# A change to a kernel

A Trainium2 kernel in raw Bass. Each change is traced through the code before it is run; then its result is given, and at the end why.

## The inputs

From the reference program:

~~~python
kernel_name = 'mk_perceiver_d1_seqx_r8_d3f6a2'
~~~

The reference program's inputs, by name, type and shape:

~~~text
x: float32 [1, 128, 512]
ctx_4096: float32 [1, 2048, 512]
mask_BxSxS2_ff0: float32 [1, 128, 2048]
L0_xattn_wq: float32 [512, 4096]
L0_xattn_wk: float32 [512, 1024]
L0_xattn_wv: float32 [512, 1024]
L0_xattn_wo: float32 [4096, 512]
L0_attn_in_proj_w: float32 [18560, 512]
L0_attn_conv_w: float32 [10240, 1, 4]
L0_attn_conv_b: float32 [10240]
L0_attn_dt_bias: float32 [128]
L0_attn_A_log: float32 [128]
L0_attn_D: float32 [128]
L0_attn_norm_weight: float32 [8192]
L0_attn_out_proj_w: float32 [512, 8192]
L0_ffn_weight_quantized: int32 [131072]
L0_ffn_weight_scales: float32 [512, 32]
L0_ffn_weight_zero_points: int32 [512, 32]
L0_ffn_bias: float32 [512]
~~~

## The kernel

This version passes the check below. Parts that the changes do not touch are left out, as marked.

~~~python
from contextlib import ExitStack
import numpy as np
import concourse.bass as bass
from concourse import mybir
F32 = mybir.dt.float32
F32R = mybir.dt.float32r
F16 = mybir.dt.float16
I32 = mybir.dt.int32
ALU = mybir.AluOpType
ACT = mybir.ActivationFunctionType
X_AXIS = mybir.AxisListType.X
P = 128
DM = 512
KC = DM // P
SK = 2048
KB = SK // 512
KT = SK // P
G = 8
HG = 4
# ... lines 20 to 31 left out
PAIRS = (slice(0, KC // 2), slice(KC // 2, KC))
HALF_STEPS = KT // 2
# ... lines 34 to 37 left out
SUM_STEPS = (1, 3)
LAST_SPREAD = 12
VALUE_TURN = 9
def at_least(eng, sem, count):
    if not isinstance(count, int) or count > 0:
        eng.wait_ge(sem, count)
def keep_wait_apart(eng):
    eng.nop(nofuse=True)
def build(nc, x, mask, ctx_t, rope_k_cos, rope_k_sin, rope_q_cos, rope_q_sin, wk, wv, wq, wo, w_dt, w_bc,
          w_hs, w_gate, w_out, conv_w, conv_b, dt_bias, a_log, d_skip, norm_w, q_packed, q_scale, q_zero,
          q_bias, out):
    with ExitStack() as whole:
        def sb(name, shape, dt=F32, scope=whole):
            return scope.enter_context(nc.sbuf_tensor(name, shape, dt))
        xres = sb("xres", [P, DM])
        for_q = ExitStack()
        qx_lo = sb("qx_lo", [P, KC, P], F32R, for_q)
        qx_hi = sb("qx_hi", [P, KC, P], F32R, for_q)
        for_q.close()
        xn = sb("xn", [P, DM])
        bias_bc = sb("bias_bc", [P, DM])
        xnT = sb("xnT", [P, KC, P])
        ident = sb("ident", [P, P])
        ones = sb("ones", [P, P])
        ones_r = sb("ones_r", [P, P], F32R)
        ident_r = sb("ident_r", [P, P], F32R)
        stats = sb("stats", [P, 2, 6])
        mean_var = sb("mean_var", [P, 2])
        var_eps = sb("var_eps", [P, 1])
        rstd = sb("rstd", [P, 1])
        half_neg = sb("half_neg", [P, 1])
        attn = ExitStack()
        ctx_hi = sb("ctx_hi", [P, KC, SK], F32R, attn)
        ctx_lo = sb("ctx_lo", [P, KC, SK], F32R, attn)
        k_hi = sb("k_hi", [P, SK], F32R, attn)
        k_lo = sb("k_lo", [P, SK], F32R, attn)
        v_hi = sb("v_hi", [P, KT, DH], F32R, attn)
        v_lo = sb("v_lo", [P, KT, DH], F32R, attn)
        cos_k = sb("cos_k", [P, SK], F32, attn)
        sin_k = sb("sin_k", [P, SK], F32, attn)
        under_mask = ExitStack()
        high_23 = sb("high_23", [P, 2, SK], F16, under_mask)
        under_mask.close()
        mask_sb = sb("mask_sb", [P, SK], F32, attn)
        under_parts = ExitStack()
        high_01 = sb("high_01", [P, 2, SK], F16, under_parts)
        under_parts.close()
        pt_hi_01 = sb("pt_hi_01", [P, 2, 512], F32R, attn)
        pt_lo_01 = sb("pt_lo_01", [P, 2, 512], F32R, attn)
        third = ExitStack()
# ... lines 88 to 91 left out
        third.close()
        to_turn = ExitStack()
        rope_a_r = sb("rope_a_r", [P, 2, 512], F32R, to_turn)
        rope_b_r = sb("rope_b_r", [P, 2, 512], F32R, to_turn)
        to_turn.close()
# ... lines 97 to 100 left out
        wqo_hi = sb("wqo_hi", [P, KC, 512], F32R, attn)
        under_weights = ExitStack()
        pt_hi_third = sb("pt_hi_third", [P, 512], F32R, under_weights)
        under_weights.close()
        wk_hi = sb("wk_hi", [P, KC, DH], F32R, attn)
        wv_hi = sb("wv_hi", [P, KC, DH], F32R, attn)
        arriving = ExitStack()
        wk_raw = sb("wk_raw", [P, KC, DH], F32, arriving)
        wv_raw = sb("wv_raw", [P, KC, DH], F32, arriving)
        wqo_raw = sb("wqo_raw", [P, KC, 512], F32, arriving)
        arriving.close()
        under_weights = ExitStack()
        pt_lo_third = sb("pt_lo_third", [P, 512], F32R, under_weights)
        under_weights.close()
        wk_lo = sb("wk_lo", [P, KC, DH], F32R, attn)
        wv_lo = sb("wv_lo", [P, KC, DH], F32R, attn)
        wqo_lo = sb("wqo_lo", [P, KC, 512], F32R, attn)
        pt_hi = [pt_hi_01[:, 0, :], pt_hi_01[:, 1, :], pt_hi_third[:, :]]
        pt_lo = [pt_lo_01[:, 0, :], pt_lo_01[:, 1, :], pt_lo_third[:, :]]
# ... lines 120 to 128 left out
        stage = ExitStack()
        ctx_raw = sb("ctx_raw", [P, KB, KC, 512], F32, stage)
        stage.close()
        output = ExitStack()
        attn_hi = sb("attn_hi", [P, HG, P], F32R, output)
        attn_lo = sb("attn_lo", [P, HG, P], F32R, output)
        output.close()
        turned = ExitStack()
        probs_r = sb("probs_r", [P, HG, SK], F32R, turned)
        turned.close()
        in_halves = ExitStack()
        halves = sb("halves", [P, HG, 2, SK], F16, in_halves)
        in_halves.close()
        probs = sb("probs", [P, HG, SK], F32, attn)
        attn.close()
        mam = ExitStack()
        arriving = ExitStack()
        w_gate_sb = sb("w_gate_sb", [P, 2, KC, 512], F32, arriving)
        arriving.close()
# ... lines 148 to 160 left out
        early = ExitStack()
        digits = sb("digits", [P, KC, DM // 2, 2], I32, early)
        early.close()
        early = ExitStack()
        levels = sb("levels", [P, KC, DM], F32, early)
        early.close()
        wT = sb("wT", [P, KC, DM], F32, mam)
        second_bc = ExitStack()
        w_bc_sb = sb("w_bc_sb", [P, 2, KC, 512], F32, second_bc)
        second_bc.close()
        w_out_lo = sb("w_out_lo", [P, 2, KC, 512], F32R, mam)
        weights = sb("weights", [P, KC, DM], F32, mam)
        last_y = ExitStack()
        y_last_hi = sb("y_last_hi", [P, 4, P], F32R, last_y)
        y_last_lo = sb("y_last_lo", [P, 4, P], F32R, last_y)
        last_y.close()
# ... lines 177 to 180 left out
        pre = ExitStack()
        bc_acc = sb("bc_acc", [P, 4 * BCC, P], F32, pre)
        bc_act = sb("bc_act", [P, 4 * BCC, P], F32, pre)
        pre.close()
# ... lines 185 to 194 left out
        to_turn = ExitStack()
        y_r = sb("y_r", [P, 2, 512], F32R, to_turn)
        to_turn.close()
        y = sb("y", [P, 2, 512], F32, mam)
        conv = sb("conv", [P, 2, 4, P], F32, mam)
        to_turn = ExitStack()
        hsT_r = sb("hsT_r", [P, 2, 4, P], F32R, to_turn)
        to_turn.close()
# ... lines 203 to 209 left out
        mam.close()
# ... lines 211 to 237 left out
        names = """consts_ready rounded_ready mask_in bias_in wk_in wv_in
            wq_in wo_in out_stored xres_half_added norm_stats norm_agg norm_eps norm_rstd xn_ready xnT_mm xnT_ready
            qx_hi_ready qx_lo_ready first_wq_hi first_wq_lo wq_hi_ready wq_lo_ready wo_hi_ready wo_lo_ready
            attn_hi_ready attn_lo_ready ctx_hi_ready ctx_lo_ready wk_hi_ready wk_lo_ready wv_hi_ready wv_lo_ready
            kproj_ready krope_mul krope_add k_hi_ready k_lo_ready qproj_ready qrope_mul qrope_add qT_mm qT_hi_ready
            qT_lo_ready vproj_ready v_copied vT_mm v_hi_ready v_lo_ready scores_ready scores_masked neg_max_ready
            probs_ready high_half_ready low_half_ready pv_step pT_mm pt_hi_ready pt_lo_ready pv_ready inv_sum_ready inv_hi_ready inv_lo_ready diag_ready
# ... lines 245 to 255 left out
        turned_high = [whole.enter_context(nc.semaphore(f"turned_high{i}")) for i in range(2)]
        turned_low = [whole.enter_context(nc.semaphore(f"turned_low{i}")) for i in range(2)]
# ... lines 258 to 262 left out
        def _(sp):
# ... lines 264 to 271 left out
            for i, two in enumerate(PAIRS):
                sp.dma_start(ctx_raw[:, 0, two, :], ctx_t[:, two, 0:512]).then_inc(first_ctx_in[i], 16)
            sp.dma_start(wqo_raw[:, :, :], wq[0]).then_inc(s["wq_in"], 16)
# ... lines 275 to 285 left out
            sp.wait_ge(s["qproj_ready"], 1)
            sp.dma_start(wqo_raw[:, :, :], wq[1]).then_inc(s["wq_in"], 16)
            sp.wait_ge(s["kproj_ready"], KB)
# ... lines 289 to 291 left out
            def turn_low(g, h):
                sp.wait_ge(s["low_half_ready"], HG * g + h + 1)
                keep_wait_apart(sp)
                sp.dma_start_transpose(halves[:, h, 1, :].rearrange("p (t q) -> p t q", q=P), halves[:, h, 0, :])\
                    .then_inc(turned_low[h % 2], 16)
            def turn_high(g, h):
                sp.wait_ge(turned_low[h % 2], 32 * g + 16 * (h // 2 + 1))
                keep_wait_apart(sp)
                sp.dma_start_transpose(halves[:, h, 0, :].rearrange("p (t q) -> p t q", q=P), high_half[h])\
                    .then_inc(turned_high[h // 2], 16)
            def reload_mask(g):
# ... lines 303 to 309 stand in the diff
                turn_high(g, 0)
                turn_high(g, 1)
            def turn_last_heads(g):
                turn_low(g, 2)
                turn_low(g, 3)
                turn_high(g, 2)
                turn_high(g, 3)
            with sp.Fori(2, G) as g:
                turn_first_heads(g - 2)
                turn_last_heads(g - 2)
                reload_mask(g - 2)
                sp.wait_ge(s["pv_step"], KT * (g - 1) - 1)
# ... lines 322 to 325 left out
                sp.dma_start(wqo_raw[:, :, :], wq[g]).then_inc(s["wq_in"], 16)
            turn_first_heads(G - 2)
            turn_last_heads(G - 2)
            reload_mask(G - 2)
            sp.wait_ge(s["oproj_ready"], HG * (G - 1))
            sp.dma_start(wqo_raw[:, :, :], wo[G - 1]).then_inc(s["wo_in"], 16)
# ... lines 332 to 334 left out
            sp.wait_ge(s["vproj_ready"], KB * G)
# ... lines 336 to 351 left out
            sp.wait_ge(s["scores_ready"], HG * KB * G)
# ... lines 353 to 390 left out
            for i, cols in enumerate(HALVES):
# ... lines 392 to 395 left out
        def _(pe):
# ... lines 397 to 400 left out
            def turn_identity(count, spare):
                for _ in range(count):
# ... lines 403 to 414 left out
            def project_k_block(g, b):
# ... lines 416 to 425 left out
                last.then_inc(s["kproj_ready"], 1)
            def project_q(g):
                if first_head(g):
                    pe.wait_ge(s["qx_lo_ready"], 1)
                for c in range(KC):
                    if first_head(g) and c == 0:
                        pe.wait_ge(s["first_wq_lo"], 1)
                    elif first_head(g) and c == 2:
                        pe.wait_ge(s["wq_lo_ready"], 1)
                    elif not first_head(g) and c % 2 == 0:
                        pe.wait_ge(s["wq_lo_ready"], 2 * g + c // 2)
                    last = pairs(oq_bank[:, :], qx_hi[:, c, :], qx_lo[:, c, :], wqo_hi[:, c, :], wqo_lo[:, c, :],
                                 c == 0, c == KC - 1)
                last.then_inc(s["qproj_ready"], 1)
# ... lines 440 to 486 left out
            def scores(g):
                pe.wait_ge(s["qT_lo_ready"], g + 1)
                for h in range(HG):
                    for b in range(KB):
                        j = KB * h + b
                        if h == 0:
                            if b in (0, KB - 1):
                                pe.wait_ge(s["xres_ready"], HG * g + 16 - HG + b // 3 + 1)
                            pe.wait_ge(s["k_lo_ready"], KB * g + b + 1)
# ... lines 496 to 498 left out
                        pairs(ring_a[b][:, :], qT_hi[:, h, :], qT_lo[:, h, :], k_hi[:, b * 512:(b + 1) * 512],
                              k_lo[:, b * 512:(b + 1) * 512], True, True).then_inc(s["scores_ready"], 1)
                    if h == 0:
                        transpose_v_block(g, KB - 1)
            def spread_inverse_sums(hi, lo):
                pe.matmul(oq_bank[:, :].rearrange("p (h t) -> p h t", h=HG), ones_r[:, :], hi, start=True, stop=False)
                pe.matmul(oq_bank[:, :].rearrange("p (h t) -> p h t", h=HG), ones_r[:, :], lo, start=False, stop=True)\
                    .then_inc(s["bcast_mm"], 1)
            def values(g, u):
                pair, step = u // HALF_STEPS, u % HALF_STEPS
                pe.wait_ge(s["pt_hi_ready"], KT * g + u + 1)
                pe.wait_ge(s["pt_lo_ready"], KT * g + u + 1)
                for j in range(2):
                    tile, cols = 2 * step + j, HALVES[j]
                    last = pairs(out_pair_bank[pair][:, 0:DM // 2], v_hi[:, tile, :], v_lo[:, tile, :],
                                 pt_hi[u % 3][:, cols], pt_lo[u % 3][:, cols], tile == 0, tile == KT - 1)
                last.then_inc(s["pv_step"], 1)
            def attend(g):
                project_v_block(g + 1, 1)
                project_v_block(g + 1, 2)
                for u in range(KT):
                    if u == HALF_STEPS:
                        pe.wait_ge(s["inverse_ready"], g + 1)
                    values(g, u)
                    if u == VALUE_TURN:
                        transpose_v_block(g + 1, 0)
                    if u == VALUE_TURN + 3:
                        transpose_v_block(g + 1, 1)
                project_v_block(g + 1, 3)
            def last_transpose(u):
                pair, tile = u // HALF_STEPS, 2 * (u % HALF_STEPS)
                if u == 0:
                    pe.wait_ge(s["probs_ready"], HG * (G - 1) + 2)
                    pe.wait_ge(s["v_lo_ready"], KB * G)
                elif u == HALF_STEPS:
                    pe.wait_ge(s["probs_ready"], HG * G - 1)
                    pe.wait_ge(s["last_exp"], KB)
                if u >= 2:
                    pe.wait_ge(s["pt_lo_ready"], KT * (G - 1) + u - 1)
                for j in range(4):
                    last = pe.transpose(ring_b[(u + 1) % 2][:, j * P:(j + 1) * P].bitcast(F32R),
                                        probs_r[:, 2 * pair + j % 2, (tile + j // 2) * P:(tile + j // 2 + 1) * P],
                                        ident_r[:, :])
                last.then_inc(s["pT_mm"], 1)
            def last_values(u):
                pair, step = u // HALF_STEPS, u % HALF_STEPS
                pe.wait_ge(s["pt_lo_ready"], KT * (G - 1) + u + 1)
                for j in range(2):
                    tile, cols = 2 * step + j, HALVES[j]
                    last = pairs(last_pv_bank[pair][:, 0:DM // 2], v_hi[:, tile, :], v_lo[:, tile, :],
                                 last_pt_hi[u % 3][:, cols], last_pt_lo[u % 3][:, cols], tile == 0,
                                 tile == KT - 1)
                if step == HALF_STEPS - 1:
                    last.then_inc(s["pv_ready"], 1)
            def last_project_out(pair, half):
                dst, cols = (oq_bank, bank[0])[half], HALVES[half]
                pe.wait_ge(s["attn_lo_ready"], 2 * (G - 1) + pair + 1)
                for h in (2 * pair, 2 * pair + 1):
                    last = pairs(dst[:, 0:DM // 2], attn_hi[:, h, :], attn_lo[:, h, :], wqo_hi[:, h, cols],
                                 wqo_lo[:, h, cols], h == 0, h == HG - 1)
                if pair == 1:
                    last.then_inc(s["half_mm"], 1)
            def attend_last():
                for u in range(KT):
                    if u == 2:
                        pe.wait_ge(s["scores_masked"], HG * KB * G - KB + 1)
# ... lines 565 to 572 left out
                last_values(KT - 2)
                pe.wait_ge(s["wo_lo_ready"], G)
                last_project_out(0, 0)
                last_values(KT - 1)
# ... lines 577 to 580 left out
            def project_out(g):
                pe.wait_ge(s["wo_lo_ready"], g + 1)
                pe.wait_ge(s["inverse_ready"], g + 1)
                for h in range(HG):
                    pe.wait_ge(s["attn_lo_ready"], 2 * g + h // 2 + 1)
                    pairs(head_out_bank[h][:, :], attn_hi[:, h, :], attn_lo[:, h, :], wqo_hi[:, h, :],
                          wqo_lo[:, h, :], True, True).then_inc(s["oproj_ready"], 1)
# ... lines 588 to 604 left out
            with pe.Fori(0, G - 1) as g:
# ... lines 606 to 610 left out
            scores(G - 1)
# ... lines 612 to 648 left out
            def last_out(i, half):
                n = CH // 2 - 1
                hi, lo = ((y_gT_hi, y_gT_lo), (y_last_hi, y_last_lo))[i]
# ... lines 652 to 655 left out
                for t in range(4):
                    pe.wait_ge(s["ygT_lo_ready"], 4 * (2 * n + i) + t + 1)
                    last = pairs(dst[:, 0:DM // 2], hi[:, t, :], lo[:, t, :], w_out_hi[:, i, t, cols],
# ... lines 659 to 739 left out
            for g in range(G):
# ... lines 741 to 758 left out
            pe.wait_ge(s["weights_ready"], 2)
            for c in range(KC):
                transpose_weights(c)
            transpose_norm(3)
            for dst, cols in zip((bank[5], bank[0]), HALVES):
                for c in range(KC):
                    pe.wait_ge(s["xnT_ready"], 2 + c // 2)
                    pe.wait_ge(s["wT_ready"], c + 1)
                    last = pe.matmul(dst[:, 0:DM // 2], xnT[:, c, :], wT[:, c, cols], start=c == 0, stop=c == KC - 1)
                last.then_inc(s["ffn_mm"], 1)
        @block.scalar
        def _(act):
# ... lines 771 to 779 stand in the diff
                               out_pair_bank[pair][:, 0:DM // 2], ACT.Copy).then_inc(s["attn_hi_ready"], 1)
            def q_high(g):
                act.wait_ge(s["qT_mm"], g + 1)
                act.activation(qT_hi[:, :, :].rearrange("p h t -> p (h t)"), ring_b[0][:, :], ACT.Copy)\
                    .then_inc(s["qT_hi_ready"], 1)
            def k_high(g, b):
                act.wait_ge(s["krope_add"], KB * g + b + 1)
                act.activation(k_hi[:, b * 512:(b + 1) * 512], rope_a[:, (b + 1) % 2, :], ACT.Copy)\
# ... lines 788 to 794 stand in the diff
                for h in range(HG):
                    act.wait_ge(s["neg_max_ready"], HG * g + h + 1)
                    act.activation(probs[:, h, :], probs[:, h, :], ACT.Exp, bias=neg_max[:, h:h + 1],
                                   accum_out=row_sum[:, h:h + 1]).then_inc(s["probs_ready"], 1)
                    act.wait_ge(s["probs_ready"], HG * g + h + 1)
                    if h == 2:
                        act.wait_ge(s["scores_masked"], HG * KB * (g + 1))
                    act.activation(high_half[h], probs[:, h, :], ACT.Copy, scale=HALF_SCALE)\
                        .then_inc(s["high_half_ready"], 1)
            def turned_high_parts(g):
                for u in range(KT):
                    pair, step = u // HALF_STEPS, u % HALF_STEPS
                    if step == 0:
                        act.wait_ge(turned_high[pair], 32 * (g + 1))
                    if u == 2:
                        act.wait_ge(s["kproj_ready"], KB * (g + 2))
                    if u >= 3:
                        act.wait_ge(s["pv_step"], KT * g + u - 2)
                    act.activation(pt_hi[u % 3].rearrange("p (t h q) -> p t h q", t=2, h=2),
                                   halves[:, 2 * pair:2 * pair + 2, 0, 2 * step * P:2 * (step + 1) * P]
                                   .rearrange("p h (t q) -> p t h q", t=2), ACT.Copy).then_inc(s["pt_hi_ready"], 1)
                    if u == SUM_STEPS[1]:
                        act.wait_ge(s["inv_sum_ready"], g + 1)
                        act.activation(inverse[:, :], inv_sum, ACT.Copy, scale=1.0 / HALF_SCALE)\
                            .then_inc(s["inverse_ready"], 1)
                    if u == 2:
                        k_high(g + 1, 2)
                    if u == 4:
                        v_copy(g + 1, 0)
                    if u == 7:
                        k_high(g + 1, 3)
                    if u == HALF_STEPS:
                        v_copy(g + 1, 1)
                    if u == HALF_STEPS + 2:
                        attn_high(g, 0)
                    if u == VALUE_TURN + 3:
                        v_high(g + 1, 0)
            def v_copy(g, b):
                act.wait_ge(s["vproj_ready"], KB * g + b + 1)
                act.wait_ge(s["krope_add"], KB * g + (KB - 1 if b == 0 else KB))
                if b >= 2:
                    act.wait_ge(s["vT_mm"], KB * g + b - 1)
                act.activation(rope_b[:, (b + 1) % 2, :], v_bank[b][:, :], ACT.Copy).then_inc(s["v_copied"], 1)
            def v_high(g, b):
                act.wait_ge(s["vT_mm"], KB * g + b + 1)
                act.activation(v_hi[:, 4 * b:4 * b + 4, :].rearrange("p t d -> p (t d)"), ring_b[b % 2][:, :],
                               ACT.Copy).then_inc(s["v_hi_ready"], 1)
# ... lines 842 to 853 left out
            def last_exps():
                for h in range(HG - 1):
                    act.wait_ge(s["neg_max_ready"], HG * (G - 1) + h + 1)
                    act.activation(probs[:, h, :], probs[:, h, :], ACT.Exp, bias=neg_max[:, h:h + 1],
                                   accum_out=row_sum[:, h:h + 1]).then_inc(s["probs_ready"], 1)
            def last_attn_high(pair):
                act.wait_ge(s["attn_out_ready"], pair + 1)
                act.activation(attn_hi[:, 2 * pair:2 * pair + 2, :].rearrange("p h t -> p (h t)"),
                               probs[:, 1, 256 * pair:256 * (pair + 1)], ACT.Copy).then_inc(s["attn_hi_ready"], 1)
            def last_pt_high():
                for u in range(KT):
                    if u == 2:
                        act.wait_ge(s["k_lo_ready"], KB * G)
                    if u % 2 == 1 and u // 2 < KB:
                        if u == 1:
                            act.wait_ge(s["neg_max_ready"], HG * G)
                        last_exp_block(u // 2)
                    act.wait_ge(s["pT_mm"], u + 1)
                    act.activation(last_pt_hi[u % 3], ring_b[(u + 1) % 2][:, :], ACT.Copy).then_inc(s["pt_hi_ready"], 1)
                    if u == LAST_SPREAD:
                        act.wait_ge(s["bcast_mm"], 1)
                        act.activation(probs[:, 2, 0:512], oq_bank[:, :], ACT.Copy).then_inc(s["bcast_ready"], 1)
                    if u == KT - 2:
                        last_attn_high(0)
            def ctx_high(b, pieces=slice(0, KC)):
                act.activation(ctx_hi[:, pieces, b * 512:(b + 1) * 512], ctx_raw[:, b, pieces, :], ACT.Copy)\
                    .then_inc(s["ctx_hi_ready"], 1)
            act.wait_ge(first_ctx_in[0], 16)
            ctx_high(0, PAIRS[0])
            act.wait_ge(s["xnT_mm"], 1)
            act.activation(qx_hi[:, :, :].rearrange("p c t -> p (c t)"), oq_bank[:, :], ACT.Copy)\
                .then_inc(s["qx_hi_ready"], 1)
            act.wait_ge(first_ctx_in[1], 16)
            ctx_high(0, PAIRS[1])
            act.wait_ge(s["wq_in"], 16)
            for two, done in zip(PAIRS, (s["first_wq_hi"], s["wq_hi_ready"])):
                act.activation(wqo_hi[:, two, :], wqo_raw[:, two, :], ACT.Copy).then_inc(done, 1)
            act.wait_ge(ctx_in[1], 16)
            ctx_high(1, PAIRS[0])
            ctx_high(1, PAIRS[1])
            def first_v_copy(b):
                act.wait_ge(s["vproj_ready"], b + 1)
                act.wait_ge(s["ctx_lo_ready"], 2 * b + 2)
                act.activation(first_v[b], first_v_bank[b][:, :], ACT.Copy).then_inc(s["v_copied"], 1)
            act.wait_ge(ctx_in[2], 16)
            ctx_high(2, PAIRS[0])
            ctx_high(2, PAIRS[1])
# ... lines 901 to 914 left out
            act.activation(rope_b[:, 0, :], first_v_bank[KB - 1][:, :], ACT.Copy).then_inc(s["v_copied"], 1)
            v_high(0, 2)
            with act.Fori(0, G - 1) as g:
# ... lines 918 to 923 left out
            v_high(G - 1, KB - 1)
# ... lines 925 to 928 left out
            act.activation(xnT[:, :, :].rearrange("p c t -> p (c t)"), oq_bank[:, :], ACT.Copy)\
                .then_inc(s["xnT_ready"], 1)
            act.wait_ge(s["xnT_ready"], 1)
            act.activation(xnT_hi[:, :, :], xnT[:, :, :], ACT.Copy).then_inc(s["xnT_hi_ready"], 1)
            act.wait_ge(s["small_in"], 112)
            act.activation(alog_bc[:, :], alog_bc[:, :], ACT.Exp).then_inc(s["neg_a"], 1)
            act.activation(same_step_bank[:, :].rearrange("p (h l) -> p h l", h=4),
                           ident[:, :].unsqueeze(1).broadcast_to([P, 4, P]), ACT.Copy).then_inc(s["same_step_ready"], 1)
# ... lines 937 to 940 left out
            for i in range(BCC):
# ... lines 942 to 950 left out
                if i == 2:
                    act.wait_ge(gate_in[0], 32)
                    act.activation(w_gate_hi[:, :, :], w_gate_sb[:, 0, :, :], ACT.Copy)\
# ... lines 954 to 959 left out
            def gate_high(n, i):
                act.wait_ge(gate_in[i], 16 * n + 32)
                act.activation(w_gate_hi[:, :, :], w_gate_sb[:, i, :, :], ACT.Copy).then_inc(s["gate_hi_ready"], 1)
            def out_high(n, i):
# ... lines 964 to 968 left out
                act.activation(w_out_hi[:, i, :, :], w_out_sb[:, i, :, :], ACT.Copy).then_inc(s["wout_hi_ready"], 1)
# ... lines 970 to 1026 left out
            act.activation(squares[:, :], hs_bank(0, 1)[:, :], ACT.Copy).then_inc(s["second_hs_copied"], 1)
# ... lines 1028 to 1036 left out
            def wT_copy(c):
                act.wait_ge(s["wT_mm"], c + 1)
                act.activation(wT[:, c, :], bank[1 + c][:, :], ACT.Copy).then_inc(s["wT_ready"], 1)
            for c in range(KC - 1):
                wT_copy(c)
            for half, cols in enumerate(HALVES):
                act.wait_ge(s["xnT_mm"], 3 + half)
                act.activation(xnT[:, PAIRS[half], :].rearrange("p c t -> p (c t)"),
                               (oq_bank, bank[6])[half][:, cols], ACT.Copy).then_inc(s["xnT_ready"], 1)
            wT_copy(KC - 1)
        @block.vector
        def _(dve):
# ... lines 1049 to 1052 left out
            def layer_norm(n, meanwhile=None):
# ... lines 1054 to 1058 left out
                dve.tensor_scalar(xn[:, :], xres[:, :], mean_var[:, 0:1], rstd[:, 0:1], ALU.subtract, ALU.mult)\
                    .then_inc(s["xn_ready"], 1)
            def k_rotate_part(g, b, part):
                blk, slot = slice(b * 512, (b + 1) * 512), (b + 1) % 2
                if part == 0:
                    dve.tensor_tensor(rope_a[:, slot, :], ring_a[b][:, :], cos_k[:, blk], ALU.mult)
                elif part == 1:
                    dve.tensor_tensor(rope_b[0:64, slot, :], ring_a[b][64:128, :], sin_k[64:128, blk], ALU.mult)
                elif part == 2:
                    dve.tensor_tensor(rope_b[64:128, slot, :], ring_a[b][0:64, :], sin_k[0:64, blk], ALU.mult)\
                        .then_inc(s["krope_mul"], 1)
                else:
                    dve.wait_ge(s["krope_mul"], KB * g + b + 1)
                    dve.tensor_tensor(rope_a[:, slot, :], rope_a[:, slot, :], rope_b[:, slot, :], ALU.add)\
                        .then_inc(s["krope_add"], 1)
            def k_rotate(g, b):
                dve.wait_ge(s["kproj_ready"], KB * g + b + 1)
                if b == 0 and not (isinstance(g, int) and g == 0):
                    dve.wait_ge(s["k_lo_ready"], KB * g)
                    dve.wait_ge(s["vT_mm"], KB * g)
                if b == 1:
                    dve.wait_ge(s["qT_mm"], g + 1)
                if b >= 2:
                    dve.wait_ge(s["k_lo_ready"], KB * g + b - 1)
                for part in range(4):
                    k_rotate_part(g, b, part)
            def q_rotate(g):
                dve.wait_ge(s["qproj_ready"], g + 1)
                q = oq_bank[:, :].rearrange("p (h two d) -> p h two d", h=HG, two=2)
                qb = rope_b[:, 0, :].rearrange("p (h two d) -> p h two d", h=HG, two=2)
# ... lines 1089 to 1097 left out
            def q_low(g):
                dve.wait_ge(s["qT_hi_ready"], g + 1)
                dve.tensor_tensor(qT_lo[:, :, :].rearrange("p h t -> p (h t)"), ring_b[0][:, :],
                                  qT_hi[:, :, :].rearrange("p h t -> p (h t)").bitcast(F32), ALU.subtract)\
                    .then_inc(s["qT_lo_ready"], 1)
            def low_half(g, h):
                dve.wait_ge(s["high_half_ready"], HG * g + h + 1)
                dve.scalar_tensor_tensor(halves[:, h, 0, :], probs[:, h, :], HALF_SCALE, high_half[h], ALU.mult,
                                         ALU.subtract).then_inc(s["low_half_ready"], 1)
            def q_and_k(g):
                low_half(g - 1, 0)
                low_half(g - 1, 1)
                k_rotate(g, 0)
# ... lines 1111 to 1113 left out
                k_rotate(g, 1)
            def v_low(g, b):
                dve.wait_ge(s["v_hi_ready"], KB * g + b + 1)
                dve.tensor_tensor(v_lo[:, 4 * b:4 * b + 4, :].rearrange("p t d -> p (t d)"), ring_b[b % 2][:, :],
                                  v_hi[:, 4 * b:4 * b + 4, :].rearrange("p t d -> p (t d)").bitcast(F32),
                                  ALU.subtract).then_inc(s["v_lo_ready"], 1)
# ... lines 1120 to 1123 left out
            def mask_scores(g):
                for h in range(HG):
                    for b in range(KB):
                        dve.wait_ge(s["mask_in"], 16 * (g + 1))
                        dve.wait_ge(s["scores_ready"], HG * KB * g + KB * h + b + 1)
                        keep_wait_apart(dve)
# ... lines 1130 to 1135 left out
                    if h == 0:
                        v_low(g, KB - 1)
                row_max(g, HG - 1)
            first_three, fourth = slice(0, HG - 1), slice(HG - 1, HG)
            def last_invert(heads, count):
                dve.reciprocal(inv_sum[:, heads], row_sum[:, heads]).then_inc(s["inv_sum_ready"], 1)
                dve.wait_ge(s["inv_sum_ready"], count)
            def last_split_inverse(heads, count):
                dve.tensor_scalar(inv_hi[:, heads], inv_sum[:, heads], 1.0, None, ALU.mult)\
                    .then_inc(s["inv_hi_ready"], 1)
                dve.wait_ge(s["inv_hi_ready"], count)
                dve.tensor_tensor(inv_lo[:, heads], inv_sum[:, heads], inv_hi[:, heads].bitcast(F32), ALU.subtract)\
# ... lines 1148 to 1152 left out
            def last_sums_step(t):
                if t == 2:
                    dve.wait_ge(s["probs_ready"], HG * G - 1)
                    last_invert(first_three, G)
# ... lines 1157 to 1163 left out
                if t == 8:
# ... lines 1165 to 1168 left out
                    last_invert(fourth, G + 1)
# ... lines 1170 to 1175 left out
            def last_scale_out(pair):
                two = slice(256 * pair, 256 * (pair + 1))
                dve.wait_ge(s["bcast_ready"], 1)
                dve.wait_ge(s["pv_ready"], 1 + pair)
                dve.tensor_tensor(probs[:, 1, two], last_pv_bank[pair][:, 0:DM // 2], probs[:, 2, two], ALU.mult)\
                    .then_inc(s["attn_out_ready"], 1)
            def last_attn_low(pair):
                two = slice(2 * pair, 2 * pair + 2)
                dve.wait_ge(s["attn_hi_ready"], 2 * (G - 1) + pair + 1)
                dve.tensor_tensor(attn_lo[:, two, :].rearrange("p h t -> p (h t)"),
                                  probs[:, 1, 256 * pair:256 * (pair + 1)],
                                  attn_hi[:, two, :].rearrange("p h t -> p (h t)").bitcast(F32), ALU.subtract)\
                    .then_inc(s["attn_lo_ready"], 1)
            def inverse_sums(g):
                dve.wait_ge(s["probs_ready"], HG * (g + 1))
# ... lines 1191 to 1221 stand in the diff
                    dve.tensor_tensor(last_pt_lo[t % 3], ring_b[(t + 1) % 2][:, :], last_pt_hi[t % 3].bitcast(F32),
                                      ALU.subtract)\
                        .then_inc(s["pt_lo_ready"], 1)
                    last_sums_step(t)
                    if t == KT - 3:
                        last_scale_out(0)
                    if t == KT - 2:
                        last_attn_low(0)
            def add_head(g, h):
                dve.wait_ge(s["oproj_ready"], HG * g + h + 1)
                dve.wait_ge(s["xres_ready"], 16 + HG * g + h)
                dve.scalar_tensor_tensor(xres[:, :], head_out_bank[h][:, :], inverse[:, h:h + 1], xres[:, :], ALU.mult,
                                         ALU.add).then_inc(s["xres_ready"], 1)
            def attn_low(g, pair):
                two = slice(2 * pair, 2 * pair + 2)
                dve.wait_ge(s["attn_hi_ready"], 2 * g + pair + 1)
                dve.tensor_tensor(attn_lo[:, two, :].rearrange("p h t -> p (h t)"), out_pair_bank[pair][:, 0:DM // 2],
                                  attn_hi[:, two, :].rearrange("p h t -> p (h t)").bitcast(F32), ALU.subtract)\
                    .then_inc(s["attn_lo_ready"], 1)
# ... lines 1241 to 1244 left out
            def ctx_low(b, i, pieces=slice(0, KC)):
                dve.wait_ge(s["ctx_hi_ready"], i)
                dve.tensor_tensor(ctx_lo[:, pieces, b * 512:(b + 1) * 512], ctx_raw[:, b, pieces, :],
                                  ctx_hi[:, pieces, b * 512:(b + 1) * 512].bitcast(F32), ALU.subtract)\
                    .then_inc(s["ctx_lo_ready"], 1)
            def first_k_rotate(b):
                dve.wait_ge(rope_k_in[b], 64 if b == 0 else 32)
                k_rotate(0, b)
            ctx_low(0, 1, PAIRS[0])
            dve.wait_ge(s["qx_hi_ready"], 1)
            dve.tensor_tensor(qx_lo[:, :, :].rearrange("p c t -> p (c t)"), oq_bank[:, :],
                              qx_hi[:, :, :].rearrange("p c t -> p (c t)").bitcast(F32), ALU.subtract)\
                .then_inc(s["qx_lo_ready"], 1)
            ctx_low(0, 2, PAIRS[1])
            for two, high, low in zip(PAIRS, ("first_wq_hi", "wq_hi_ready"), ("first_wq_lo", "wq_lo_ready")):
                dve.wait_ge(s[high], 1)
                dve.tensor_tensor(wqo_lo[:, two, :], wqo_raw[:, two, :], wqo_hi[:, two, :].bitcast(F32), ALU.subtract)\
                    .then_inc(s[low], 1)
            ctx_low(1, 3, PAIRS[0])
            ctx_low(1, 4, PAIRS[1])
            dve.wait_ge(rope_k_in[0], 64)
            q_rotate(0)
            ctx_low(2, 5, PAIRS[0])
            ctx_low(2, 6, PAIRS[1])
            first_k_rotate(0)
            q_low(0)
            first_k_rotate(1)
            ctx_low(3, 7)
            first_k_rotate(2)
            v_low(0, 0)
            first_k_rotate(3)
            v_low(0, 1)
            v_low(0, 2)
# ... lines 1278 to 1284 stand in the diff
                add_head(g, 1)
                add_head(g, 2)
                add_head(g, 3)
                v_low(g + 1, 2)
            def low_digits():
                dve.wait_ge(s["dequant_in"], 48)
                dve.tensor_scalar(digits[:, :, :, 0], packed[:, :, :], 15, None, ALU.bitwise_and)\
                    .then_inc(s["digits_ready"], 1)
            def high_digits():
                dve.tensor_scalar(digits[:, :, :, 1], packed[:, :, :], 4, None, ALU.arith_shift_right)\
                    .then_inc(s["digits_ready"], 1)
            def subtract_zeros(rows):
                dve.wait_ge(s["digits_ready"], 2)
                for o in rows:
                    dve.tensor_tensor(levels[:, o, :].rearrange("p (g k) -> p g k", g=QG),
                                      digits[:, o, :, :].rearrange("p (g k) two -> p g (k two)", g=QG),
                                      zero_sb[:, o, :].unsqueeze(2).broadcast_to([P, QG, DM // QG]), ALU.subtract)\
                        .then_inc(s["digits_off"], 1)
            mask_scores(G - 1)
# ... lines 1304 to 1306 left out
            for half, src in enumerate((oq_bank, bank[0])):
# ... lines 1308 to 1322 left out
            dve.tensor_tensor(xnT_lo[:, :, :], xnT[:, :, :], xnT_hi[:, :, :].bitcast(F32), ALU.subtract)\
# ... lines 1324 to 1377 left out
            def ygT_low(n, i, last_chunk=False):
                c = 2 * n + i
                for t in range(4):
                    if last_chunk or t == 0:
                        dve.wait_ge(s["ygT_hi_ready"], 4 * c + (2 * (t // 2 + 1) if last_chunk else 4))
                    hi, lo = (y_last_hi, y_last_lo) if last_chunk else (y_gT_hi, y_gT_lo)
                    dve.scalar_tensor_tensor(lo[:, t, :], ygT_bank(t, c)[:, t * P:(t + 1) * P],
                                             nw[:, bass.ds(4 * c + t, 1)], hi[:, t, :].bitcast(F32),
                                             ALU.mult, ALU.subtract).then_inc(s["ygT_lo_ready"], 1)
# ... lines 1387 to 1468 left out
            for half, src in enumerate((bank[6], bank[0])):
# ... lines 1470 to 1477 left out
            dve.tensor_scalar(xn[:, :], xres[:, :], mean_var[:, 0:1], None, ALU.subtract).then_inc(s["xn_ready"], 1)
# ... lines 1479 to 1481 left out
            dve.wait_ge(s["ffn_bias"], 1)
            dve.wait_ge(s["norm_rstd"], 3)
            for half, src in enumerate((bank[5], bank[0])):
                cols = HALVES[half]
                dve.wait_ge(s["ffn_mm"], half + 1)
                dve.scalar_tensor_tensor(xres[:, cols], src[:, 0:DM // 2], rstd[:, 0:1], xres[:, cols], ALU.mult,
                                         ALU.add).then_inc(s["ffn_added"], 1)
        @block.gpsimd
        def _(pool):
            def norm_scale(n):
                pool.wait_ge(s["norm_agg"], n)
                pool.tensor_scalar(var_eps[:, :], mean_var[:, 1:2], EPS, None, ALU.add).then_inc(s["norm_eps"], 1)
                pool.wait_ge(s["norm_eps"], n)
                pool.tensor_tensor(rstd[:, :], var_eps[:, :], half_neg[:, :], ALU.pow).then_inc(s["norm_rstd"], 1)
            def split_weight(raw, hi, lo, arrived, hi_done, lo_done, g):
                pool.wait_ge(arrived, 16 * (g + 1))
                keep_wait_apart(pool)
                pool.tensor_copy(hi[:, :, :], raw[:, :, :]).then_inc(hi_done, 1)
                pool.wait_ge(hi_done, g + 1)
                pool.tensor_tensor(lo[:, :, :], raw[:, :, :], hi[:, :, :].bitcast(F32), ALU.subtract)\
                    .then_inc(lo_done, 1)
            def k_low(g, blocks=range(KB)):
                for b in blocks:
                    blk = slice(b * 512, (b + 1) * 512)
                    pool.wait_ge(s["k_hi_ready"], KB * g + b + 1)
                    pool.tensor_tensor(k_lo[:, blk], rope_a[:, (b + 1) % 2, :], k_hi[:, blk].bitcast(F32),
                                       ALU.subtract)\
                        .then_inc(s["k_lo_ready"], 1)
            def split_wk(g):
# ... lines 1511 to 1516 stand in the diff
                        pool.wait_ge(s["wo_hi_ready"], g + 1)
                    last = pool.tensor_tensor(wqo_lo[:, h, :], wqo_raw[:, h, :], wqo_hi[:, h, :].bitcast(F32),
                                              ALU.subtract)
                    if h == HG - 1:
                        last.then_inc(s["wo_lo_ready"], 1)
            pool.memset(half_neg[:, :], -0.5).then_inc(s["consts_ready"], 1)
            pool.memset(ones[:, :], 1.0).then_inc(s["consts_ready"], 1)
            pool.wait_ge(s["consts_ready"], 2)
            pool.tensor_copy(ones_r[:, :], ones[:, :]).then_inc(s["rounded_ready"], 1)
            pool.affine_select(out=ident[:, :], in_=ones[:, :], compare_op=ALU.is_equal, fill=0.0, base=0,
                               pattern=[[-1, P]], channel_multiplier=1).then_inc(s["consts_ready"], 1)
            pool.wait_ge(s["consts_ready"], 3)
            pool.tensor_copy(ident_r[:, :], ident[:, :]).then_inc(s["rounded_ready"], 1)
            norm_scale(1)
            split_wk(0)
            split_wv(0)
            k_low(0)
            def split_wq(g):
                pool.wait_ge(s["wq_hi_ready"], g + 1)
                for two in PAIRS:
                    pool.tensor_tensor(wqo_lo[:, two, :], wqo_raw[:, two, :], wqo_hi[:, two, :].bitcast(F32),
                                       ALU.subtract).then_inc(s["wq_lo_ready"], 1)
            split_wk(1)
# ... lines 1540 to 1555 stand in the diff
                pool.wait_ge(s["wout_hi_ready"], 2 * n + i + 1)
                pool.tensor_tensor(w_out_lo[:, i, :, :], w_out_sb[:, i, :, :], w_out_hi[:, i, :, :].bitcast(F32),
                                   ALU.subtract).then_inc(s["wout_lo_ready"], 1)
            def gate_low(n, i):
                pool.wait_ge(s["gate_hi_ready"], 2 * n + i + 1)
                pool.tensor_tensor(w_gate_lo[:, i, :, :], w_gate_sb[:, i, :, :], w_gate_hi[:, :, :].bitcast(F32),
                                   ALU.subtract).then_inc(s["gate_lo_ready"], 1)
            def last_gate_low():
                pool.wait_ge(s["gate_hi_ready"], CH)
                for two in PAIRS:
                    pool.tensor_tensor(w_gate_lo[:, 1, two, :], w_gate_sb[:, 1, two, :],
                                       w_gate_hi[:, two, :].bitcast(F32), ALU.subtract).then_inc(s["last_gate_lo"], 1)
            def group_norm(n):
# ... lines 1569 to 1571 left out
                keep_wait_apart(pool)
# ... lines 1573 to 1580 left out
            pool.tensor_tensor(w_gate_lo[:, 0, :, :], w_gate_sb[:, 0, :, :], w_gate_hi[:, :, :].bitcast(F32),
                               ALU.subtract).then_inc(s["first_gate_lo"], 1)
# ... lines 1583 to 1617 left out
def _rope_tables():
    freq = _F(1.0) / _F(10000.0) ** (np.arange(0, DH, 2, dtype=_F) / _F(DH))
    angle = np.arange(SK, dtype=_F)[:, None] * freq[None, :].astype(_F)
# ... lines 1621 to 1625 left out
def kernel(**inputs):
# ... lines 1627 to 1632 left out
    gate_end, hs_end, bc_end = INTER, 2 * INTER, 2 * INTER + 2 * G * NS
    k_cos, k_sin, q_cos, q_sin = _rope_tables()
    laid = {
        "x": a["x"][0],
        "mask": a["mask_BxSxS2_ff0"][0],
        "ctx_t": a["ctx_4096"][0].T.reshape(KC, P, SK).transpose(1, 0, 2),
# ... lines 1639 to 1642 left out
        "wo": a["L0_xattn_wo"].reshape(G, HG, DH, DM).transpose(0, 2, 1, 3),
# ... lines 1644 to 1668 left out
~~~

## The check

Each version is built for the chip and then run in the instruction-level simulator with its race detector on. The run must end, and the outputs must be finite and agree with the reference within bounds. A version can fail by a data race, a semaphore race, a deadlock, NaN or inf, wrong values, a read of memory that it has not written, or a refusal by the build. The simulator fills memory that was never written with NaN and refuses most reads of bytes that still belong to an earlier tile.

## Change 1, to the kernel above

~~~diff
--- before.py
+++ after.py
@@ -303,7 +303,7 @@
                 sp.wait_ge(turned_high[1], 32 * (g + 1))
                 sp.dma_start(mask_sb[:, :], mask).then_inc(s["mask_in"], 16)
             def turn_first_heads(g):
-                sp.wait_ge(s["qproj_ready"], g + 2)
+                sp.wait_ge(s["wq_lo_ready"], 2 * g + 3)
                 sp.dma_start(wqo_raw[:, :, :], wo[g]).then_inc(s["wo_in"], 16)
                 turn_low(g, 0)
                 turn_low(g, 1)
@@ -771,9 +771,6 @@
             def wq_high(g):
                 act.wait_ge(s["wq_in"], 16 * (g + 1))
                 act.activation(wqo_hi[:, :, :], wqo_raw[:, :, :], ACT.Copy).then_inc(s["wq_hi_ready"], 1)
-            def wo_high(g):
-                act.wait_ge(s["wo_in"], 16 * (g + 1))
-                act.activation(wqo_hi[:, :, :], wqo_raw[:, :, :], ACT.Copy).then_inc(s["wo_hi_ready"], 1)
             def attn_high(g, pair):
                 act.wait_ge(s["pv_step"], KT * g + HALF_STEPS * (pair + 1))
                 act.activation(attn_hi[:, 2 * pair:2 * pair + 2, :].rearrange("p h t -> p (h t)"),
@@ -788,7 +785,6 @@
                     .then_inc(s["k_hi_ready"], 1)
             def q_and_k_high(g):
                 k_high(g, 0)
-                wo_high(g - 1)
                 q_high(g)
                 k_high(g, 1)
             def exps_and_halves(g):
@@ -1191,31 +1187,13 @@
                 if not (isinstance(g, int) and g == 0):
                     dve.wait_ge(s["qT_mm"], g + 2)
                 dve.reciprocal(inv_sum, row_sum[:, :]).then_inc(s["inv_sum_ready"], 1)
-            def turned_low_parts(g):
-                for u in range(KT):
-                    pair, step = u // HALF_STEPS, u % HALF_STEPS
-                    if step == 0:
-                        dve.wait_ge(turned_high[pair], 32 * (g + 1))
-                    if u == 2:
-                        dve.wait_ge(s["kproj_ready"], KB * (g + 2))
-                    if u >= 3:
-                        dve.wait_ge(s["pv_step"], KT * g + u - 2)
-                    dve.tensor_copy(pt_lo[u % 3].rearrange("p (t h q) -> p t h q", t=2, h=2),
-                                    halves[:, 2 * pair:2 * pair + 2, 1, 2 * step * P:2 * (step + 1) * P]
-                                    .rearrange("p h (t q) -> p t h q", t=2)).then_inc(s["pt_lo_ready"], 1)
-                    if u == SUM_STEPS[0]:
-                        inverse_sums(g)
-                    if u == 2:
-                        k_rotate(g + 1, 2)
-                        dve.wait_ge(s["k_lo_ready"], KB * (g + 1) + 2)
-                    if 3 <= u <= 6:
-                        k_rotate_part(g + 1, 3, u - 3)
-                    if u == 7:
-                        q_low(g + 1)
-                    if u == HALF_STEPS + 4:
-                        attn_low(g, 0)
-                    if u == VALUE_TURN + 4:
-                        v_low(g + 1, 0)
+            def rotations_and_lows(g):
+                k_rotate(g + 1, 2)
+                inverse_sums(g)
+                q_low(g + 1)
+                k_rotate(g + 1, 3)
+                attn_low(g, 0)
+                v_low(g + 1, 0)
             def last_low_parts():
                 for t in range(KT):
                     dve.wait_ge(s["pt_hi_ready"], KT * (G - 1) + t + 1)
@@ -1278,7 +1256,7 @@
             with dve.Fori(0, G - 1) as g:
                 mask_scores(g)
                 q_and_k(g + 1)
-                turned_low_parts(g)
+                rotations_and_lows(g)
                 attn_low(g, 1)
                 v_low(g + 1, 1)
                 add_head(g, 0)
@@ -1511,6 +1489,27 @@
                 split_weight(wk_raw, wk_hi, wk_lo, s["wk_in"], s["wk_hi_ready"], s["wk_lo_ready"], g)
             def split_wv(g):
                 split_weight(wv_raw, wv_hi, wv_lo, s["wv_in"], s["wv_hi_ready"], s["wv_lo_ready"], g)
+            def wo_high(g):
+                pool.wait_ge(s["wo_in"], 16 * (g + 1))
+                pool.wait_ge(s["qproj_ready"], g + 2)
+                keep_wait_apart(pool)
+                pool.tensor_copy(wqo_hi[:, :, :], wqo_raw[:, :, :]).then_inc(s["wo_hi_ready"], 1)
+            def turned_low_parts(g):
+                for u in range(KT):
+                    pair, step = u // HALF_STEPS, u % HALF_STEPS
+                    if step == 0:
+                        pool.wait_ge(turned_low[0], 32 * g + 16 * (pair + 1))
+                        pool.wait_ge(turned_low[1], 32 * g + 16 * (pair + 1))
+                    if u == 2:
+                        pool.wait_ge(s["kproj_ready"], KB * (g + 2))
+                    if u >= 3:
+                        pool.wait_ge(s["pv_step"], KT * g + u - 2)
+                    keep_wait_apart(pool)
+                    pool.tensor_copy(pt_lo[u % 3].rearrange("p (t h q) -> p t h q", t=2, h=2),
+                                     halves[:, 2 * pair:2 * pair + 2, 1, 2 * step * P:2 * (step + 1) * P]
+                                     .rearrange("p h (t q) -> p t h q", t=2)).then_inc(s["pt_lo_ready"], 1)
+                    if u == 2:
+                        k_low(g + 1, range(1, 3))
             def wo_low_quarters(g):
                 for h in range(HG):
                     if h == 0:
@@ -1540,16 +1539,20 @@
             split_wv(1)
             with pool.Fori(1, G - 1) as g:
                 split_wq(g)
+                wo_high(g - 1)
+                wo_low_quarters(g - 1)
                 k_low(g, range(1))
-                wo_low_quarters(g - 1)
-                k_low(g, range(1, KB))
+                turned_low_parts(g - 1)
+                k_low(g, range(3, KB))
                 pool.wait_ge(s["pv_step"], KT * g - 1)
                 split_wk(g + 1)
                 split_wv(g + 1)
             split_wq(G - 1)
+            wo_high(G - 2)
+            wo_low_quarters(G - 2)
             k_low(G - 1, range(1))
-            wo_low_quarters(G - 2)
-            k_low(G - 1, range(1, KB))
+            turned_low_parts(G - 2)
+            k_low(G - 1, range(3, KB))
             split_weight(wqo_raw, wqo_hi, wqo_lo, s["wo_in"], s["wo_hi_ready"], s["wo_lo_ready"], G - 1)
             norm_scale(2)
             def out_low(n, i):
~~~

### Trace

1. Hunks in order.
- SP `turn_first_heads`: the gate on the `wo[g]` load into `wqo_raw` changes from `qproj_ready >= g+2` to `wq_lo_ready >= 2g+3`.
- ACT: `wo_high` is deleted, along with its call in `q_and_k_high`.
- DVE: `turned_low_parts` becomes `rotations_and_lows`. The `pt_lo` copies leave, with their waits on `turned_high`, `kproj_ready` and `pv_step`, and the explicit `k_lo_ready` wait. `q_low` now precedes `k_rotate(g+1, 3)`.
- DVE loop: the call is renamed.
- Pool gains `wo_high` (`wo_in`, `qproj_ready`, `wqo_hi`) and `turned_low_parts` (`turned_low[0/1]`, `kproj_ready`, `pv_step`, `halves`, `pt_lo`, and `k_low` of blocks 1 and 2 at u=2).
- Pool loop and tail: the order becomes split_wq, wo_high, wo_low_quarters, k_low block 0, turned_low_parts, k_low block 3.

2. Is `wq_lo_ready >= 2g+3` the right count for overwriting `wqo_raw`? In group 0 the DVE loop raises `first_wq_lo` once and `wq_lo_ready` once, so the value is 1. Each `split_wq` adds two: 3 after `split_wq(1)`, 5 after `split_wq(2)`, and 2(g+1)+1 = 2g+3 after `split_wq(g+1)`. For g=0 the gate is 3, for g=3 it is 9, for g=6 it is 15. `split_wq` itself waits `wq_hi_ready >= g+1`, so the ACT read of the raw weights is also over. The raw buffer is free at that count.

3. The new gate no longer says that PE has finished with `wqo_hi`. Can `wo_high` overwrite query weights still in use? Pool `wo_high(g)` carries `pool.wait_ge(s["qproj_ready"], g + 2)`, and `project_q(g+1)` makes that count on its last matmul. `wo_low_quarters` follows with a wait on `wo_hi_ready`, so `wqo_lo` is covered as well. `tensor_copy` and `tensor_tensor` here touch SBUF only, which is legal for Pool. This place is ordered.

4. Is the set of counts on `turned_low` correct for the low transposes? `turn_low(g,h)` increments `turned_low[h % 2]` by 16. Heads 0 and 2 use index 0, heads 1 and 3 use index 1. At g=0, pair 0 waits for 16 on both and pair 1 for 32 on both. At g=3 they are 112 and 128; at g=6, 208 and 224. `turn_low(g,2)` is issued only after `turn_high(g,0)` has waited for 32g+16, so increments of two transposes do not mix in one count. The bytes `halves[:, h, 1, :]` have therefore landed when Pool reads them.

5. `halves` lies where `probs` lies. Does DVE `mask_scores(g+1)` overwrite `halves` while Pool still reads it? The masking waits `scores_ready` of group g+1. PE `values(g,15)` waits `pt_lo_ready >= 16g+16`, and PE issues `scores(g+1)` in a later trip. DVE also waits `oproj_ready` in `add_head`, and `project_out` comes behind the same values. The PE loop body is left out, but the order of these parts within one group is forced by the data. Nothing is found here.

6. The removed DVE code waited `turned_high[pair] >= 32*(g+1)`; Pool waits only on `turned_low`. The source read does not need the high transposes. Does the destination? The allocations read:
`high_01 = sb("high_01", [P, 2, SK], F16, under_parts)`, `under_parts.close()`, then `pt_hi_01` and `pt_lo_01`, both `[P, 2, 512]` F32R.
`high_01` spans 2·2048·2 = 8192 bytes per partition: head 0 at 0..4095, head 1 at 4096..8191. After the close the next tensors take the same place: `pt_hi_01` is 2·512·4 = 4096 bytes at 0..4095, and `pt_lo_01` is at 4096..8191. So `pt_lo[0]` covers bytes 4096..6143 and `pt_lo[1]` covers 6144..8191, exactly the head 1 half of `high_01`.

7. Who uses `high_01`? The list `high_half` is defined in left-out lines. Its printed uses are the ACT write `high_half[h]`, the DVE read in `low_half` and the DMA source in `turn_high`. The only tensors printed of that shape are `high_01` and `high_23`, `[P, 2, SK]` each, for four heads. The SP `reload_mask` waits `turned_high[1]` before loading `mask_sb`, which lies over `high_23`. That matches heads 2 and 3 in `high_23`, hence heads 0 and 1 in `high_01`. So `turn_high(g,1)` reads the bytes that `pt_lo[0]` and `pt_lo[1]` write.

8. First trip by hand, g=0. SP issues `turn_low(0,0)` and `turn_low(0,1)`, then `turn_high(0,0)` waits `turned_low[0] >= 16`. `turn_high(0,1)` waits `turned_low[1] >= 16` and starts its DMA reading `high_half[1]`. Pool in trip g=1 runs `split_wq(1)`, `wo_high(0)`, `wo_low_quarters(0)`, `k_low(1, range(1))`, then waits the same two counts, 16 and 16. With those met, Pool writes `pt_lo[0]` at u=0. Both the read by `turn_high(0,1)` and the Pool write are released by the same event, and neither waits for the other.

9. Might another Pool wait imply `turned_high[0] >= 32`? `wo_in >= 16` comes from a DMA issued before the transposes. `qproj_ready >= 2` is PE work from wq. `k_hi_ready` for block 0 of group 1 comes from ACT `k_high(1,0)`, in `q_and_k_high`, whose printed body has no transposed input; ACT waits `turned_high` only in `turned_high_parts`. The `krope_add` behind it follows DVE `low_half(0,0)` and `low_half(0,1)`, which precede the transposes. `kproj_ready >= 8` stands at u=2, after `pt_lo[0]` and `pt_lo[1]` are written, and `pv_step` starts at u=3. SP issue order gives no help: the Trainium skill's page on DMA says the ordering an author has is the completion semaphore. No chain closes it.

10. Later trips are alike: at g=3, Pool passes at 112 on both while `turn_high(3,1)` may still be reading; g=6 runs the same call in the tail. For pair 1 the slots are `pt_lo[u % 3]`, whose waits on `pv_step` follow PE values that needed `pt_hi`, and so `turned_high[0]`. The exposure is u=0 and u=1 of each group.

11. Does a hang come first? Pool u=2 calls `k_low(g+1, range(1,3))`, needing `k_high(g+1,2)`. ACT reaches that after its own u=2 copy. Its rotation waits `k_lo_ready >= 4(g+1)+1`, which Pool's block 0 gave. DVE `k_rotate(g+1,3)` then needs count 4(g+1)+2, given by Pool block 1. `inverse_sums` precedes `q_low`, and ACT's u=3 wait on `inv_sum_ready` is met. No cycle appears.

12. Weighing: the count changes and the moved `wo_high` hold. The `pt_lo` destination lost the only wait that kept it off `high_01`'s head 1 while the DMA transpose reads it. It is met in group 0 on every schedule as an unordered pair, whether or not the timing damages values. The forecast is a data race between Pool's `pt_lo` write and `turn_high(g,1)`'s read.

Verdict before the run: it fails with a data race (chance of passing: 4 in 100).

### Result

The version failed with a data race.

~~~text
RaceCondition: Single-core race (core 0)
WRITE(wqo_raw) without proper synchronization with prior op READ(wqo_lo) which is PE instruction #228, but this WRITE is only synchronized with PE instructions through #190. The current op is SDMA packets on HWDGE queue of SP (qSPDynamicHW) engines 0,1,2,3,4,5,6,7,8,9,10,11,12,13,14,15 (#23 on engine 0).
Prior Instruction I-653 :  PE Matmult out=[dt.float32@bank7_set:[[512, 128], [1, 512]]] in=[dt.float32r@wqo_lo_set:[[2048, 128], [1, 512]], dt.float32r@qx_hi_set:[[512, 128], [1, 128]]] start_tensor_calc=False stop_tensor_calc=False tile_size=(128, 128) tile_position=(0, 0) 
Current Instruction I-94 :  SP DMACopy out=[dt.float32@wqo_raw_set:[[2048, 128], [1, 2048]], R64[SP_bcreg0_lo:SP_bcreg0_hi]] in=[dt.float32@in_wo_set:R[SP_tmp_92][[2048, 128], [1, 2048]], R64[SP_bcreg0_lo:SP_bcreg0_hi]] queue=qSPDynamicHW mode=Copy oob_is_err=True cce_op=AluOpType.bypass single_packet=False ant_dge_precooked=True  update:S[wo_in]+=16
~~~

## Trying a fix

The message names an SP load of `wo` into `wqo_raw`. It is ordered after PE only through #190, while matmul #228 still reads `wqo_lo` against `qx_hi`, as `project_q` does. After `arriving.close()` the `_lo` weights are allocated like the raw ones, so `wqo_lo` lies on `wqo_raw`. Replacing `qproj_ready >= g + 2` by `wq_lo_ready >= 2 * g + 3` proves the split finished, just when PE may start reading; step 2 missed this. The load needs `project_q(g + 1)` complete. The wait in Pool `wo_high` comes after the load, so SP needs its old gate. The same slip stands in Pool `turned_low_parts`: by steps 6 to 10, `pt_lo[0]` and `pt_lo[1]` likely lie on the source of `turn_high(g, 1)`. Pool needs `turned_high[0] >= 32 * (g + 1)` before u=0.

~~~diff
--- before.py
+++ after.py
@@ -304,5 +304,5 @@
                 sp.dma_start(mask_sb[:, :], mask).then_inc(s["mask_in"], 16)
             def turn_first_heads(g):
-                sp.wait_ge(s["wq_lo_ready"], 2 * g + 3)
+                sp.wait_ge(s["qproj_ready"], g + 2)
                 sp.dma_start(wqo_raw[:, :, :], wo[g]).then_inc(s["wo_in"], 16)
                 turn_low(g, 0)
@@ -1501,4 +1501,6 @@
                         pool.wait_ge(turned_low[0], 32 * g + 16 * (pair + 1))
                         pool.wait_ge(turned_low[1], 32 * g + 16 * (pair + 1))
+                    if u == 0:
+                        pool.wait_ge(turned_high[0], 32 * (g + 1))
                     if u == 2:
                         pool.wait_ge(s["kproj_ready"], KB * (g + 2))
~~~

`qproj_ready` covers both the split and PE's last query read. Two high transposes of 16 make `turned_high[0]` 32 per group, so the Pool wait covers heads 0 and 1. Neither transpose needs Pool's `pt_lo` copies or `k_low` blocks 1 and 2, so no cycle is seen. The moved copies remain on Pool. The main risk is an overlay or wait in a left-out line that leaned on the removed DVE waits; the printed chains otherwise close. Chance of passing: 77 in 100.

The patched version passed the check.

The pass confirms that the restored SP gate closes the reported fault; the patched version was not run on a chip. The patch cures that fault and gives up the earlier `wo` load. The `turned_high[0]` hunk was not tested alone and rests on the left-out `high_half`. "just when PE may start reading" is inexact: count 2g+2 already releases the first half of `project_q(g + 1)`, and 2g+3 releases the second.

## Why change 1 failed

A DMA write to bytes that two tensors share must be ordered, by its own wait, through a chain of waits or by an explicit drain, after an engine's last earlier use of those bytes through either tensor. That the two tensors share bytes comes from the code's scoped allocations. Before the change, SP's wait on PE's projection count protected these lines. A chip would likely be exposed too: the Trainium skill's page on DMA says that any semaphore wait happens on the issuing sequencer before dispatch, and SP's changed wait was on a Pool count that does not cover PE's reads.

The trace in hindsight. Wrong cause: the trace settled on `pt_lo` over `high_01`. Step 2 held the deciding count but not the overlay. "The raw buffer is free at that count" is false: at 2g+3 those bytes hold low query weights that PE still has to read. Step 3 holds for Pool's own writes to `wqo_hi` and `wqo_lo`. As statements about the bytes of `wqo_lo`, its "`wqo_lo` is covered as well" and "This place is ordered" go too far: the DMA into `wqo_raw` can write those bytes before `wo_high`'s wait. Step 12, "the count changes and the moved `wo_high` hold", is false for the count.

The second race of steps 6 to 10 is likely real, but no message shows it. Which tensor holds head 1 rests on the left-out `high_half`. The patched version waits for both high transposes of pair 0 before u=0, so it does not have that race; its pass does not prove that the wait was needed.

To carry over. When a DMA's gate moves from the consumer's count to the producer's, work out from the scoped allocations every tensor that shares the destination bytes, and check that the new gate, or a chain of waits behind it, covers the last use of those bytes through each.
